# A change to a kernel

A Trainium2 kernel in Tile for eight cores. Each change is traced through the code before it is run; then its result is given, and at the end why.

## The inputs

From the reference program:

~~~python
kernel_name = 'mk_conv_preact_d1_conv_nhwc768_r2_8650c2'
_drawn_inputs = setup_float32
def setup_float32(seed: int=0):
    np.random.seed(seed)
    _w = jnp.asarray
    def _rec_inputs():
        import jax
        import jax.numpy as jnp
        _gk = jax.random.key(0)
        x = -0.0002221 + 1 * jax.random.normal(jax.random.fold_in(_gk, 1), (8, 32, 32, 384), jnp.float32)
        return x
    x = _rec_inputs()
    def _L0_conv_setup():
        import jax, jax.numpy as jnp
        import numpy as np
        DIM = 384
        NUM_BLOCKS = 4
        BLOCK = DIM // NUM_BLOCKS
        SCALE = 0.02
        def _block_mul(t, w):
            return jnp.einsum('...bd,bdk->...bk', t, w)
        key = jax.random.key(0)
        ks = jax.random.split(key, 7)
        x = jax.random.normal(ks[0], (8, 32, 32, DIM), dtype=jnp.float32)
        w1 = SCALE * jax.random.normal(ks[1], (2, NUM_BLOCKS, BLOCK, BLOCK), dtype=jnp.float32)
        b1 = SCALE * jax.random.normal(ks[2], (2, NUM_BLOCKS, BLOCK), dtype=jnp.float32)
        w2 = SCALE * jax.random.normal(ks[3], (2, NUM_BLOCKS, BLOCK, BLOCK), dtype=jnp.float32)
        b2 = SCALE * jax.random.normal(ks[4], (2, NUM_BLOCKS, BLOCK), dtype=jnp.float32)
        lim = 1.0 / np.sqrt(DIM)
        bias_w = jax.random.uniform(ks[5], (DIM, DIM), minval=-lim, maxval=lim, dtype=jnp.float32)
        bias_b = jax.random.uniform(ks[6], (DIM,), minval=-lim, maxval=lim, dtype=jnp.float32)
        return {'x': x, 'w1': w1, 'b1': b1, 'w2': w2, 'b2': b2, 'bias_w': bias_w, 'bias_b': bias_b}
    _L0_conv_all = _L0_conv_setup()
    _L0_conv_in = {k: v for k, v in _L0_conv_all.items() if k in ('w1', 'b1', 'w2', 'b2', 'bias_w', 'bias_b')}
    del _L0_conv_all
    return {'x': x, 'L0_conv_w1': _L0_conv_in['w1'], 'L0_conv_b1': _L0_conv_in['b1'], 'L0_conv_w2': _L0_conv_in['w2'], 'L0_conv_b2': _L0_conv_in['b2'], 'L0_conv_bias_w': _L0_conv_in['bias_w'], 'L0_conv_bias_b': _L0_conv_in['bias_b']}
def setup_float32(seed=0):
    import zlib
    import numpy as np
    out = dict(_drawn_inputs(seed))
    spreads = {}
    factors = {'L0_conv_b1': 8.0}
    for name, (base, spread) in spreads.items():
        noise = np.random.default_rng([zlib.crc32(name.encode()), seed]).standard_normal(out[name].shape)
        drawn = base * np.exp(spread * noise) if base else spread * noise
        out[name] = jnp.asarray(drawn.astype(out[name].dtype))
    for name, factor in factors.items():
        out[name] = (out[name] * factor).astype(out[name].dtype)
    return out
def setup_inputs():
    return {k: jnp.asarray(v).astype(jnp.bfloat16) for k, v in setup_float32(0).items()}
~~~

## The kernel

This version passes the check below.

~~~python
import numpy as np
import ml_dtypes
from concourse import mybir, bass
from concourse.libnrt import PhysicalAddress, get_dma_mask_from_physical, logical_to_physical_core_id
BF = mybir.dt.bfloat16
F32 = mybir.dt.float32
AF = mybir.ActivationFunctionType
ALU = mybir.AluOpType
def input_shard_spec():
    return {"x": (("core_a", "core_b", "hbm"), None, None, None)}
def _tables():
    th = 2 * np.pi / 32
    n = np.arange(32)
    D = np.zeros((4, 32, 16, 4, 2))
    for h4 in range(4):
        for k in range(16):
            D[h4, :, k, h4, 0] = np.cos(th * k * n)
            D[h4, :, k, h4, 1] = -np.sin(th * k * n)
        D[h4, :, 0, h4, 1] = np.cos(np.pi * n)
    D = D.reshape(128, 128)
    I = np.eye(128)
    C = np.cos(th * np.outer(n, n))
    S = np.sin(th * np.outer(n, n))
    G3 = np.zeros((2, 32, 2, 2, 2, 32))
    for k in range(2):
        G3[k, :, 0, 0, k] = C / 32
        G3[k, :, 0, 1, k] = -S / 32
        G3[k, :, 1, 0, k] = S / 32
        G3[k, :, 1, 1, k] = C / 32
    G32 = np.tile(G3[0][:, :, :, 0].reshape(32, 128), (4, 1))
    G3 = G3.reshape(2, 8, 4, 256).transpose(1, 0, 2, 3)
    G3 = np.tile(G3.reshape(64, 256), (2, 1))
    C5 = C.reshape(32, 4, 2, 4) / 32
    S5 = S.reshape(32, 4, 2, 4) / 32
    HA = np.zeros((2, 2, 32, 2, 2, 4, 2, 2, 4, 2))
    for k in range(2):
        for w in range(2):
            HA[k, w, :, k, 0, :, :, w, :, 0] = C5
            HA[k, w, :, k, 1, :, :, w, :, 0] = -S5
            HA[k, w, :, k, 0, :, :, w, :, 1] = S5
            HA[k, w, :, k, 1, :, :, w, :, 1] = C5
    H0 = HA[:, :, :, 0].copy()
    H0[0, 0, :, :, :, :, 0, :, 1] = 0
    HA = HA.reshape(128, 512)
    H0 = H0.reshape(128, 256)
    H16 = np.zeros((128, 4, 2, 2, 4, 2))
    H16[0:32, :, :, 0, :, 1] = C5
    H16[32:64, :, :, 0, :, 1] = -S5
    H16[65, :, :, 0, :, 0] = 1.0
    H16 = H16.reshape(128, 128)
    W7 = np.zeros((4, 2, 2, 4, 2, 2, 2, 4, 32))
    for p in range(8):
        for kk in range(2):
            kw = 2 * p + kk
            re = (1.0 if kw == 0 else 2.0) * np.cos(th * kw * n)
            im = np.cos(np.pi * n) if kw == 0 else -2.0 * np.sin(th * kw * n)
            for h4 in range(4):
                for e in range(2):
                    W7[p % 4, e, kk, h4, 0, p // 4, e, h4] = re
                    W7[p % 4, e, kk, h4, 1, p // 4, e, h4] = im
    W7 = W7.reshape(128, 512)
    WB = np.zeros((128, 4, 32))
    kw = np.arange(1, 16)[:, None]
    WB[66, 0] = 1.0 + 2.0 * np.cos(th * kw * n).sum(0) + np.cos(np.pi * n)
    WB[67, 0] = -2.0 * np.sin(th * kw * n).sum(0)
    WB = WB.reshape(128, 128)
    CB = np.tile(WB[67:68], (128, 1))
    g = np.arange(96) // 12
    A = (g[:, None] == g[None, :]) / 12288.0
    bf = lambda a: np.ascontiguousarray(a).astype(ml_dtypes.bfloat16)
    return (bf(D), bf(I),
            bf(np.concatenate([G3, G32], 1)),
            bf(np.concatenate([HA, H0, H16, WB, W7, CB], 1)), A.astype(np.float32))
def kernel(tc, ins, outs):
    nc = tc.nc
    x = ins["x"]
    out = outs[0]
    tA, tI, tB, tC, tM = _tables()
    dA = nc.inline_tensor(tA, name="tab_a")
    dI = nc.inline_tensor(tI, name="tab_i")
    dB = nc.inline_tensor(tB, name="tab_b")
    dC = nc.inline_tensor(tC, name="tab_c")
    dM = nc.inline_tensor(tM, name="tab_m")
    xv = x.rearrange("b h w c -> (b h w) c").rearrange("(t p) c -> p t c", p=128)
    ov = out.rearrange("b h w c -> (b h w) c").rearrange("(r t p) c -> r p t c", p=128, r=8)
    E = mybir.EngineType
    with tc.sbuf_pool(name="sb", bufs=1) as pool:
        xs = pool.tile([128, 8, 384], BF, name="xs")
        ta = pool.tile([128, 128], BF, name="ta")
        idt = pool.tile([128, 128], BF, name="idt")
        tb = pool.tile([128, 384], BF, name="tb")
        tcc = pool.tile([128, 1664], BF, name="tcc")
        mm = pool.tile([96, 96], F32, name="mm")
        xsq = pool.tile([128, 8, 384], BF, name="xsq")
        w1c = pool.tile([96, 4, 2, 2, 96], BF, name="w1c")
        w2i = pool.tile([128, 3, 96], BF, name="w2i")
        w2n = pool.tile([96, 2, 4, 96], BF, name="w2n")
        w4 = pool.tile([128, 2, 2, 3, 96], BF, name="w4")
        bwn = pool.tile([128, 3, 384], BF, name="bwn")
        b2c = pool.tile([96, 4], BF, name="b2c")
        b2f = pool.tile([96, 4], F32, name="b2f")
        b2k = pool.tile([96, 4, 128], BF, name="b2k")
        scr = pool.tile([128, 2], F32, name="scr")
        eps = pool.tile([128, 1], F32, name="eps")
        ones = pool.tile([128, 1], BF, name="ones")
        wrm = pool.tile([128, 512], BF, name="wrm")
        T24 = pool.tile([128, 4, 96], BF, name="T24")
        gat = pool.tile([128, 8, 8, 384], BF, name="gat")
        osb = pool.tile([128, 8, 384], BF, name="osb")
        Dm = ta[:]
        Id = idt[:]
        G3 = tb[:, 0:256].rearrange("p (i n) -> p i n", i=2)
        G32 = tb[:, 256:384].rearrange("p (i n) -> p i n", i=2)
        HA = tcc[:, 0:512].rearrange("p (k i t m) -> p k i t m", k=2, i=2, t=4)
        H0 = tcc[:, 512:768].rearrange("p (i t m) -> p i t m", i=2, t=4)
        H16 = tcc[:, 768:896].rearrange("p (t m) -> p t m", t=4)
        WB = tcc[:, 896:1024]
        CB = tcc[0:96, 1536:1664]
        W7 = tcc[:, 1024:1536].rearrange("p (q e m) -> p q e m", q=2, e=2)
        nc.vector.memset(wrm[:], 0.0)
        nc.vector.memset(scr[:], 1.0)
        nc.vector.memset(eps[:], 1e-5)
        nc.vector.memset(ones[:], 1.0)
        nc.gpsimd.memset(T24[:], 0.0)
        Y = pool.tile([97, 4, 1024], BF, name="Y")
        Yz = pool.tile([96, 4, 128], BF, name="Yz")
        Y16 = pool.tile([97, 4, 32], BF, name="Y16")
        Yr = Y[0:96].rearrange("p j (a g w h r) -> p j a g w h r", a=8, g=8, w=2, h=4)
        YW = Y[0:96].rearrange("p j (a g e) -> p (j a) g e", a=8, g=8)
        w1s = pool.tile([97, 4, 2, 192], BF, name="w1s")
        w1, w2, b1, b2 = (ins["L0_conv_" + n] for n in ("w1", "w2", "b1", "b2"))
        w2v = w2.rearrange("r b (i j) k -> (b i) r j k", j=3)
        T24f = T24[:].rearrange("p b k -> p (b k)")
        nc.sync.dma_start(out=xs[:, 0:2], in_=xv[:, 0:2])
        nc.scalar.dma_start(out=ta[:], in_=dA[:, :])
        nc.sync.dma_start(out=xs[:, 2:4], in_=xv[:, 2:4])
        nc.scalar.dma_start(out=xs[:, 4:6], in_=xv[:, 4:6])
        nc.sync.dma_start(out=xs[:, 6:8], in_=xv[:, 6:8])
        nc.sync.dma_start(out=w1c[:, :, 0, 1], in_=w1[1].rearrange("b d k -> d b k"))
        nc.sync.dma_start(out=mm[:], in_=dM[:, :])
        nc.sync.dma_start(out=w1c[:, :, 0, 0], in_=w1[0].rearrange("b d k -> d b k"))
        nc.sync.dma_start(out=idt[:], in_=dI[:, :])
        nc.sync.dma_start(out=w2n[:], in_=w2.rearrange("r b d k -> d r b k"))
        nc.sync.dma_start(out=bwn[:], in_=ins["L0_conv_bias_w"].rearrange("(s p) c -> p s c", p=128))
        for r in range(2):
            nc.sync.dma_start(out=w1s[96:97, :, 0, 96 * r:96 * r + 96], in_=b1[r:r + 1])
        nc.sync.dma_start(out=w4[:, 0, 0], in_=w2v[:, 0])
        nc.sync.dma_start(out=w2i[:], in_=w2v[:, 1])
        nc.sync.dma_start(out=tb[:], in_=dB[:, :])
        nc.sync.dma_start(out=tcc[:], in_=dC[:, :])
        nc.sync.dma_start(out=b2c[:], in_=b2[0].rearrange("b k -> k b"))
        nc.sync.dma_start(out=T24f[67:68], in_=b2[1:2].rearrange("r b k -> r (b k)"))
        nc.sync.dma_start(out=T24f[66:67], in_=b2[0:1].rearrange("r b k -> r (b k)"))
        nc.sync.dma_start(out=T24f[65:66], in_=ins["L0_conv_bias_b"].rearrange("(o c) -> o c", o=1))
        nc.scalar.activation(out=scr[:, 1:2], in_=scr[:, 0:1], func=AF.Sqrt)
        nc.vector.memset(Y[96:97], 0.0)
        nc.vector.memset(Y[96:97].rearrange("p j (a g w h r) -> p j a g w h r", a=8, g=8, w=2, h=4)[:, :, :, 0, :, 0, 0], 32.0)
        nc.vector.memset(Y16[96:97], 0.0)
        nc.vector.memset(Y16[96:97, :, 0:1], 32.0)
        w2T = pool.tile([96, 2, 4, 96], BF, name="w2T")
        bwS = pool.tile([96, 4, 384], BF, name="bwS")
        P = [pool.tile([128, 2, 2, 4, 96], BF, name=f"P{g}") for g in range(2)]
        P4 = pool.tile([128, 2, 96], BF, name="P4")
        R = [pool.tile([128, 3, 2, 4, 32], BF, name=f"R{t}") for t in range(4)]
        R4 = pool.tile([128, 3, 2, 32], BF, name="R4")
        T2 = [pool.tile([128, 2, 2, 4, 96], BF, name=f"T2{g}") for g in range(2)]
        U = [pool.tile([128, 2, 384], BF, name=f"U{t}") for t in range(4)]
        dcs = pool.tile([96, 4, 32], F32, name="dcs")
        st = pool.tile([96, 8], F32, name="st")
        nm32 = pool.tile([96, 4], F32, name="nm32")
        m2 = pool.tile([96, 4], F32, name="m2")
        nv = pool.tile([96, 4], F32, name="nv")
        sd = pool.tile([96, 4], F32, name="sd")
        rs = pool.tile([96, 4], F32, name="rs")
        rs32 = pool.tile([96, 4], F32, name="rs32")
        mms = nc.tensor.matmul
        v, s = nc.vector, nc.scalar
        TT = [(0, 1), (2, 3)]
        with tc.manual_schedule(engines={E.PE, E.Activation, E.DVE, E.Pool}):
            def evac(dst, src, eng):
                if eng == 0:
                    s.copy(out=dst, in_=src)
                else:
                    v.tensor_copy(out=dst, in_=src)
            pA = tc.psum_pool(name="pA", bufs=1)
            p1 = tc.psum_pool(name="p1", bufs=1, side="right")
            pool_of = {"a": pA.__enter__()}
            pp = p1.__enter__()
            turn = {"a": 0, "b": 0}
            def ps(tag):
                turn[tag] ^= 1
                return pool_of[tag].tile([128, 2, 512], F32, name="ps" + tag, tag=f"{tag}{1 - turn[tag]}")
            spt = ps("a")
            sp = spt[:, 0]
            for i in range(5):
                mms(spt[:, 1], wrm[:, 0:128], wrm[:], start=True, stop=True)
            mms(sp[0:96, 0:4], wrm[:, 0:96], wrm[:, 0:4], start=True, stop=False)
            pt = [None] * 8
            def D(t):
                if t == 4:
                    pt4 = ps("a")
                    pt[t] = pt4[:, 0]
                else:
                    pt[t] = pp.tile([128, 512], F32, name="pt", tag=f"pt{(0, 1, 2, 3, 0, 0, 1, 2)[t]}")
                for b in range(4):
                    mms(pt[t][0:96, b * 128:(b + 1) * 128], xs[:, t, 96 * b:96 * b + 96], Dm, start=True, stop=True)
            def sq(t, e):
                if e == 0:
                    s.activation(out=xsq[:, t], in_=xs[:, t], func=AF.Square)
                elif e == 1:
                    v.tensor_tensor(out=xsq[:, t], in0=xs[:, t], in1=xs[:, t], op=ALU.mult)
                else:
                    nc.gpsimd.tensor_tensor(out=xsq[:, t], in0=xs[:, t], in1=xs[:, t], op=ALU.mult)
            def sqm(t, stop=False):
                for b in range(4):
                    mms(sp[0:96, b:b + 1], xsq[:, t, 96 * b:96 * b + 96], ones[:], start=False, stop=(stop and b == 3))
            def dc(t, e):
                evac(dcs[:, :, 4 * t:4 * t + 4], pt[t][0:96].rearrange("p (b n) -> p b n", b=4)[:, :, 0:8:2], e)
            def ev(t, e):
                evac(YW[:, :, t], pt[t][0:96].rearrange("p (a e) -> p a e", e=16), e)
            def ev5(k):
                evac(YW[:, 16 * k:16 * k + 16, 5], pt[5][0:96, 256 * k:256 * k + 256].rearrange("p (a e) -> p a e", e=16), 0)
            def add(t, u, eng):
                eng.tensor_tensor(out=xsq[:, t], in0=xsq[:, t], in1=xsq[:, u], op=ALU.add)
            sq(0, 2)
            sq(1, 1)
            D(0)
            sq(2, 2)
            dc(0, 0)
            ev(0, 0)
            D(1)
            sq(3, 1)
            dc(1, 1)
            ev(1, 1)
            D(2)
            sq(4, 2)
            add(0, 2, nc.gpsimd)
            add(1, 3, v)
            dc(2, 0)
            ev(2, 0)
            D(3)
            sq(5, 1)
            sq(7, 1)
            add(5, 7, v)
            dc(3, 1)
            D(4)
            sq(6, 0)
            dc(4, 0)
            ev(4, 0)
            D(5)
            dc(5, 1)
            D(6)
            D(7)
            dc(6, 0)
            ev(6, 0)
            ev5(0)
            dc(7, 1)
            v.tensor_reduce(out=st[:, 0:4], in_=dcs[:], axis=mybir.AxisListType.X, op=ALU.add)
            turn["a"] = 1
            pw = ps("a")
            for t in (1, 4, 5, 6, 0):
                sqm(t, t == 0)
            mn = pp.tile([128, 512], F32, name="pt", tag="pt1")
            mms(mn[0:96, 0:4], mm[:], st[:, 0:4], start=True, stop=True)
            s.copy(out=st[:, 4:8], in_=sp[0:96, 0:4])
            ev(7, 0)
            ev5(1)
            ev(3, 1)
            v.tensor_scalar(out=nm32[:], in0=mn[0:96, 0:4], scalar1=-32.0, scalar2=None, op0=ALU.mult)
            v.scalar_tensor_tensor(out=m2[:], in0=nm32[:], scalar=-1.0 / 32, in1=mn[0:96, 0:4], op0=ALU.mult, op1=ALU.mult)
            v.tensor_scalar(out=w1c[:, :, 1, 0], in0=w1c[:, :, 0, 1], scalar1=-1.0, scalar2=None, op0=ALU.mult)
            mms(sp[0:96, 12:16], mm[:], st[:, 4:8], start=True, stop=True)
            for r in (1, 0):
                for b in range(4):
                    mms(pw[0:96, r, b * 96:(b + 1) * 96], w2n[:, r, b], Id[0:96, 0:96], start=True, stop=True)
            nc.gpsimd.tensor_copy(out=w1c[:, :, 1, 1], in_=w1c[:, :, 0, 0])
            nc.gpsimd.tensor_copy(out=Yz[:], in_=Y[0:96, :, 1:256:2])
            nc.gpsimd.memset(Yz[:].rearrange("p j (a g w h) -> p j a g w h", a=2, g=8, w=2)[:, :, 0, :, 0, :], 0.0)
            pb = [pp.tile([128, 512], F32, name="pt", tag=f"pt{(3, 1, 2, 0)[b]}") for b in range(4)]
            for b in range(4):
                for sc in range(3):
                    mms(pb[b][0:96, sc * 128:(sc + 1) * 128], bwn[:, sc, 96 * b:96 * b + 96], Id, start=True, stop=True)
            for i in range(2):
                mms(pb[i][:, 384:512], wrm[:, 0:128], wrm[:, 0:128], start=True, stop=True)
            v.tensor_tensor(out=nv[:], in0=sp[0:96, 12:16], in1=m2[:], op=ALU.subtract)
            v.tensor_copy(out=w1s[0:96, 0, :, 0:97:96], in_=w1c[:, 0, :, :, 0])
            s.activation(out=sd[:], in_=nv[:], func=AF.Sqrt, bias=eps[0:96])
            s.copy(out=w2T[:, 1], in_=pw[0:96, 1, 0:384].rearrange("p (b k) -> p b k", b=4))
            s.copy(out=w2T[:, 0], in_=pw[0:96, 0, 0:384].rearrange("p (b k) -> p b k", b=4))
            v.reciprocal(out=rs[:], in_=sd[:])
            for b in range(4):
                o, i = w1s[0:96, b].rearrange("p i k -> p (i k)"), w1c[:, b].rearrange("p i r k -> p (i r k)")
                v.tensor_scalar(out=o, in0=i, scalar1=rs[:, b:b + 1], scalar2=None, op0=ALU.mult)
                if b == 0:
                    v.tensor_scalar(out=rs32[:], in0=rs[:], scalar1=1.0 / 32, scalar2=None, op0=ALU.mult)
            for b in (0, 3, 1, 2):
                if b == 3:
                    v.tensor_scalar(out=bwS[:, b], in0=pb[b][0:96, 0:384], scalar1=rs32[:, b:b + 1], scalar2=None,
                                    op0=ALU.mult)
                else:
                    s.mul(out=bwS[:, b], in_=pb[b][0:96, 0:384], mul=rs32[:, b:b + 1])
            p1.__exit__(None, None, None)
            p2 = tc.psum_pool(name="p2", bufs=1, side="right")
            pool_of["b"] = p2.__enter__()
            for b in range(4):
                nc.gpsimd.tensor_scalar(out=Yr[:, b, 0, :, 0, :, 0], in0=Yr[:, b, 0, :, 0, :, 0], scalar1=nm32[:, b:b + 1],
                                        scalar2=None, op0=ALU.add)
            nc.gpsimd.tensor_copy(out=Y16[0:96].rearrange("p j (g h) -> p j g h", g=8), in_=Yr[:, :, 0, :, 0, :, 1])
            nc.gpsimd.tensor_scalar(out=w4[:, 1, 0], in0=w2i[:], scalar1=-1.0, scalar2=None, op0=ALU.mult)
            nc.gpsimd.tensor_copy(out=b2f[:], in_=b2c[:])
            for b in range(4):
                nc.gpsimd.tensor_scalar(out=b2k[:, b], in0=CB, scalar1=b2f[:, b:b + 1], scalar2=None, op0=ALU.mult)
            def W2(pr, r, js):
                for i, j in enumerate(js):
                    for b in range(4):
                        mms(pr[32 * b:32 * b + 32, i, 384:480], w2T[:, r[i], b, j:j + 94:3], w2n[:, 1, b],
                            start=True, stop=True)
            def S2(g):
                pr = [ps("ab"[g]), ps("ab"[g])]
                if g == 0:
                    W2(pr[0], (1, 1), (0, 1))
                else:
                    W2(pr[0], (0, 0), (0, 1))
                    W2(pr[1], (0, 1), (2, 2))
                for b in range(4):
                    for i, t in reversed(list(enumerate(TT[g]))):
                        o = pr[b // 2][:, b % 2, 192 * i:192 * i + 192]
                        mms(o, Y[:, b, 256 * t:256 * t + 256:2], w1s[:, b, 0], start=True, stop=False)
                        mms(o, Yz[:, b] if t == 0 else Y[0:96, b, 256 * t + 1:256 * t + 256:2], w1s[0:96, b, 1],
                            start=False, stop=True)
                    if g == 0 and b == 3:
                        for r in range(2):
                            for c in range(4):
                                lo, hi = 32 * c, 32 * c + 32
                                mms(pr[1][lo:hi, r, 384:480], Y16[:, c], w1s[:, c, 0, 96 * r:96 * r + 96], start=True, stop=True,
                                    tile_position=(0, lo))
                    if b % 2:
                        k = b // 2
                        evac(P[g][:, :, :, 2 * k:2 * k + 2].rearrange("p t r b k -> p b (t r) k"),
                             pr[k][:, :, 0:384].rearrange("p b (a k) -> p b a k", a=4), k)
                if g == 0:
                    evac(P4[:], pr[1][:, :, 384:480], 1)
                    s.mul(out=w4[:, 1, 1, 0:2], in_=pr[0][:, :, 384:480], mul=-1.0)
                    nc.gpsimd.tensor_tensor(out=w4[:, 1, 1, 0:2], in0=w4[:, 1, 1, 0:2], in1=w4[:, 0, 0, 0:2], op=ALU.add)
                else:
                    s.copy(out=w4[:, 0, 1, 0:2], in_=pr[0][:, :, 384:480])
                    v.tensor_copy(out=w4[:, 0, 1, 2], in_=pr[1][:, 0, 384:480])
                    v.scalar_tensor_tensor(out=w4[:, 1, 1, 2], in0=pr[1][:, 1, 384:480], scalar=-1.0, in1=w4[:, 0, 0, 2],
                                           op0=ALU.mult, op1=ALU.add)
            def S3(g):
                pr = [ps("ab"[g]), ps("ab"[g])]
                if g == 1:
                    for j in range(3):
                        for ri in range(2):
                            for b in range(4):
                                lo, hi = 32 * b, 32 * b + 32
                                o = pr[0][lo:hi, j // 2, 384 + 64 * (j % 2):448 + 64 * (j % 2)]
                                mms(o, P4[lo:hi, ri, j:j + 94:3],
                                    G32[lo:hi, ri],
                                    start=(ri == 0), stop=(ri == 1), tile_position=(lo, lo))
                for i in range(2):
                    for j in range(3):
                        for ri in range(2):
                            for k in range(2):
                                lo, hi = 64 * k, 64 * k + 64
                                mms(pr[i][:, k, j * 128:(j + 1) * 128],
                                    P[g][lo:hi, i, ri].rearrange("p b k -> p (b k)")[:, j:j + 382:3], G3[lo:hi, ri],
                                    start=(ri == 0), stop=(ri == 1), tile_position=(lo, 0))
                if g == 1:
                    s.activation(out=R4[:, 0:2].rearrange("p j r n -> p (j r n)"), in_=pr[0][:, 0, 384:512], func=AF.Relu)
                    s.activation(out=R4[:, 2].rearrange("p r n -> p (r n)"), in_=pr[0][:, 1, 384:448], func=AF.Relu)
                for i, t in enumerate(TT[g]):
                    src = pr[i][:, :, 0:384].rearrange("p k (a n) -> p k a n", a=6)
                    dst = R[t][:].rearrange("p j r (k w) n -> p k (j r) (w n)", k=2)
                    if i == 0:
                        s.activation(out=dst, in_=src, func=AF.Relu)
                    else:
                        v.tensor_scalar(out=dst, in0=src, scalar1=0.0, scalar2=None, op0=ALU.max)
            def S4(g):
                pr = [ps("ab"[g]), ps("ab"[g])]
                for i, t in enumerate(TT[g]):
                    for j in range(3):
                        for ri in range(2):
                            for b in range(4):
                                lo, hi = 32 * b, 32 * b + 32
                                mms(pr[b // 2][:, b % 2, 192 * i:192 * i + 192], R[t][lo:hi, j, ri].rearrange("p g k -> p (g k)"),
                                    w4[lo:hi, ri, :, j], start=(j == 0 and ri == 0), stop=(j == 2 and ri == 1),
                                    tile_position=(lo, 0))
                for k in range(2):
                    evac(T2[g][:, :, :, 2 * k:2 * k + 2].rearrange("p t r b k -> p b (t r) k"),
                         pr[k][:, :, 0:384].rearrange("p b (a k) -> p b a k", a=4), k)
            S2(0)
            S2(1)
            S3(0)
            S3(1)
            S4(0)
            S4(1)
            pA.__exit__(None, None, None)
            p3 = tc.psum_pool(name="p3", bufs=1)
            pu = p3.__enter__()
            p2.__exit__(None, None, None)
            p4 = tc.psum_pool(name="p4", bufs=1, side="right")
            po_pool = p4.__enter__()
            up = {}
            def bias(TP, q):
                u = up[TP, q] = pu.tile([128, 512], F32, name="pu", tag=f"u{2 * (TP % 2) + q}")
                for b in range(4):
                    for i in range(4):
                        o = 128 * (4 * q + i) + 32 * TP
                        mms(u[32 * i:32 * i + 32, 0:384], Y[0:96, b, o:o + 32], bwS[:, b], start=(b == 0), stop=False,
                            tile_position=(0, 32 * i))
            def S4k():
                k4 = [pu.tile([128, 512], F32, name="pu", tag=f"u{2 + b}") for b in range(2)]
                k4 += [po_pool.tile([128, 512], F32, name="po", tag=f"o{2 + b}") for b in range(2)]
                for j in range(3):
                    for ri in range(2):
                        for r in range(2):
                            for b in range(4):
                                lo, hi = 32 * b, 32 * b + 32
                                mms(k4[b][32 * r:32 * r + 32, 0:96], R4[lo:hi, j, ri], w4[lo:hi, ri, r, j],
                                    start=(j == 0 and ri == 0), stop=(j == 2 and ri == 1), tile_position=(lo, 32 * r))
                s.copy(out=T24[0:64, 0], in_=k4[0][0:64, 0:96])
                s.copy(out=T24[0:64, 1], in_=k4[1][0:64, 0:96])
                v.tensor_copy(out=T24[0:64, 2], in_=k4[2][0:64, 0:96])
                v.tensor_copy(out=T24[0:64, 3], in_=k4[3][0:64, 0:96])
            def S5(TP, q):
                u = up[TP, q]
                for ri in range(2):
                    for i in range(4):
                        p = 4 * q + i
                        t, k = p // 2, p % 2
                        g = 0 if t in TT[0] else 1
                        mms(u[32 * i:32 * i + 32, 0:384], H0[:, ri, TP] if p == 0 else HA[:, k, ri, TP],
                            T2[g][:, TT[g].index(t), ri].rearrange("p b k -> p (b k)"),
                            start=False, stop=(ri == 1 and p > 0), tile_position=(0, 32 * i))
                if q == 0:
                    mms(u[0:32, 0:384], H16[:, TP], T24f, start=False, stop=True, tile_position=(0, 0))
                evac(U[TP][:, q], u[:, 0:384], q)
            def S7(TP):
                po = [po_pool.tile([128, 512], F32, name="po", tag=f"o{2 * (TP % 2) + e}") for e in range(2)]
                if TP == 0:
                    mms(po[0][:, 0:384], WB, T24f, start=True, stop=False)
                    for b in range(4):
                        mms(po[0][:, 96 * b:96 * b + 96], b2k[:, b], w2n[:, 1, b], start=False, stop=False)
                for q, e in ((1, 0), (0, 0), (1, 1), (0, 1)):
                    mms(po[e][:, 0:384], W7[:, q, e], U[TP][:, q], start=(q == 1 and TP + e > 0), stop=(q == 0))
                    if q == 0:
                        v.tensor_tensor(out=osb[:, 2 * TP + e], in0=po[e][:, 0:384], in1=xs[:, 2 * TP + e, 0:384], op=ALU.add)
            bias(0, 1)
            bias(0, 0)
            S4k()
            S5(0, 1)
            S5(0, 0)
            for TP in range(4):
                if 0 < TP < 3:
                    bias(TP + 1, 1)
                S7(TP)
                if TP < 3:
                    if TP == 0:
                        bias(1, 1)
                    S5(TP + 1, 1)
                    bias(TP + 1, 0)
                    S5(TP + 1, 0)
            p3.__exit__(None, None, None)
            p4.__exit__(None, None, None)
        with tc.collective(replica_groups=[list(range(8))], shared_outs=[gat[:]], sems=8) as cc:
            for arm in tc.SwitchCoreId([E.Pool, E.SP]):
                rank = arm.logical % 8
                node = arm.node_id_4
                phys = lambda lg: logical_to_physical_core_id(lg, node, trn_type="TRN2")
                root = phys(arm.logical - rank)
                if rank:
                    dst = PhysicalAddress.from_phys(root, node_id=node)
                    mask = get_dma_mask_from_physical(arm.pa.phys, root)
                    for T in range(8):
                        cc.remote_dma(gat[:, T, rank], osb[:, T], remote_sem=cc.sems[T],
                                      pid=dst.pnc, routing_id=dst.rid, dma_engine_mask=mask)
                else:
                    cc.wait_entry_barrier(synchronizes=[gat[:]])
                    inc = sum(bin(get_dma_mask_from_physical(phys(arm.logical + r), root)).count("1") for r in range(1, 8))
                    for T in range(8):
                        nc.sync.dma_start(out=ov[0][:, T], in_=osb[:, T])
                        if T % 2:
                            for T1 in (T - 1, T):
                                cc.wait_inc(cc.sems[T1], inc, acquire=[gat[:, T1]])
                                nc.sync.dma_start(out=ov[1:8, :, T1].rearrange("r p c -> p r c"), in_=gat[:, T1, 1:8])
~~~

## The check

Each version is built for the chip and then run in the instruction-level simulator with its race detector on. The run must end, and the outputs must be finite and agree with the reference within bounds. A version can fail by a data race, a semaphore race, a deadlock, NaN or inf, wrong values, a read of memory that it has not written, or a refusal by the build. The simulator fills memory that was never written with NaN and refuses most reads of bytes that still belong to an earlier tile. Tile gives a tile its slot at its first write; tiles of one tag take their slots in the order in which the code first writes them, while other ready work may be reordered; a deadlock over slots is found when the kernel is built. The race detector takes semaphore waits and drains, with what follows from them, as order. Queue order serves between TensorE's matmuls and transposes, except in the row-tile case below; on another engine it does not order a compute instruction's write after an earlier compute instruction's read, whatever the distance. It also counts as data races, when nothing orders them, two engines on one PSUM bank and 32-partition quadrant, reads included; two matmuls from different row tiles of one tiling mode into one bank and quadrant; and two Pool instructions in which different Q7 cores both read or both write the same 16 partitions, the cores being counted from each operand's start partition. A wait on an engine's compute instruction covers its earlier compute instructions. Most reads of SBUF or PSUM bytes last written under another tensor's name are refused, padding included.

## Change 1, to the kernel above

~~~diff
--- before.py
+++ after.py
@@ -175,7 +175,7 @@
         rs32 = pool.tile([96, 4], F32, name="rs32")
         mms = nc.tensor.matmul
         v, s = nc.vector, nc.scalar
-        TT = [(0, 1), (2, 3)]
+        TT = [(2, 3), (0, 1)]
         with tc.manual_schedule(engines={E.PE, E.Activation, E.DVE, E.Pool}):
             def evac(dst, src, eng):
                 if eng == 0:
@@ -233,7 +233,6 @@
             dc(1, 1)
             ev(1, 1)
             D(2)
-            sq(4, 2)
             add(0, 2, nc.gpsimd)
             add(1, 3, v)
             dc(2, 0)
@@ -241,6 +240,7 @@
             D(3)
             sq(5, 1)
             sq(7, 1)
+            sq(4, 1)
             add(5, 7, v)
             dc(3, 1)
             D(4)
@@ -250,30 +250,31 @@
             D(5)
             dc(5, 1)
             D(6)
+            sqm(1)
             D(7)
             dc(6, 0)
+            dc(7, 0)
             ev(6, 0)
-            ev5(0)
-            dc(7, 1)
             v.tensor_reduce(out=st[:, 0:4], in_=dcs[:], axis=mybir.AxisListType.X, op=ALU.add)
             turn["a"] = 1
             pw = ps("a")
-            for t in (1, 4, 5, 6, 0):
-                sqm(t, t == 0)
+            for t in (0, 6, 4, 5):
+                sqm(t, t == 5)
             mn = pp.tile([128, 512], F32, name="pt", tag="pt1")
             mms(mn[0:96, 0:4], mm[:], st[:, 0:4], start=True, stop=True)
             s.copy(out=st[:, 4:8], in_=sp[0:96, 0:4])
-            ev(7, 0)
-            ev5(1)
+            ev5(0)
             ev(3, 1)
             v.tensor_scalar(out=nm32[:], in0=mn[0:96, 0:4], scalar1=-32.0, scalar2=None, op0=ALU.mult)
-            v.scalar_tensor_tensor(out=m2[:], in0=nm32[:], scalar=-1.0 / 32, in1=mn[0:96, 0:4], op0=ALU.mult, op1=ALU.mult)
+            s.activation(out=m2[:], in_=mn[0:96, 0:4], func=AF.Square)
+            ev5(1)
             v.tensor_scalar(out=w1c[:, :, 1, 0], in0=w1c[:, :, 0, 1], scalar1=-1.0, scalar2=None, op0=ALU.mult)
             mms(sp[0:96, 12:16], mm[:], st[:, 4:8], start=True, stop=True)
             for r in (1, 0):
                 for b in range(4):
                     mms(pw[0:96, r, b * 96:(b + 1) * 96], w2n[:, r, b], Id[0:96, 0:96], start=True, stop=True)
             nc.gpsimd.tensor_copy(out=w1c[:, :, 1, 1], in_=w1c[:, :, 0, 0])
+            nc.gpsimd.tensor_copy(out=Y16[0:96].rearrange("p j (g h) -> p j g h", g=8), in_=Yr[:, :, 0, :, 0, :, 1])
             nc.gpsimd.tensor_copy(out=Yz[:], in_=Y[0:96, :, 1:256:2])
             nc.gpsimd.memset(Yz[:].rearrange("p j (a g w h) -> p j a g w h", a=2, g=8, w=2)[:, :, 0, :, 0, :], 0.0)
             pb = [pp.tile([128, 512], F32, name="pt", tag=f"pt{(3, 1, 2, 0)[b]}") for b in range(4)]
@@ -285,12 +286,13 @@
             v.tensor_tensor(out=nv[:], in0=sp[0:96, 12:16], in1=m2[:], op=ALU.subtract)
             v.tensor_copy(out=w1s[0:96, 0, :, 0:97:96], in_=w1c[:, 0, :, :, 0])
             s.activation(out=sd[:], in_=nv[:], func=AF.Sqrt, bias=eps[0:96])
+            ev(7, 0)
             s.copy(out=w2T[:, 1], in_=pw[0:96, 1, 0:384].rearrange("p (b k) -> p b k", b=4))
             s.copy(out=w2T[:, 0], in_=pw[0:96, 0, 0:384].rearrange("p (b k) -> p b k", b=4))
             v.reciprocal(out=rs[:], in_=sd[:])
             for b in range(4):
-                o, i = w1s[0:96, b].rearrange("p i k -> p (i k)"), w1c[:, b].rearrange("p i r k -> p (i r k)")
-                v.tensor_scalar(out=o, in0=i, scalar1=rs[:, b:b + 1], scalar2=None, op0=ALU.mult)
+                for i in range(2) if b == 0 else (slice(0, 2),):
+                    v.tensor_scalar(out=w1s[0:96, b, i].rearrange("p i (r k) -> p i r k", r=2) if b else w1s[0:96, b, i].rearrange("p (r k) -> p r k", r=2), in0=w1c[:, b, i], scalar1=rs[:, b:b + 1], scalar2=None, op0=ALU.mult)
                 if b == 0:
                     v.tensor_scalar(out=rs32[:], in0=rs[:], scalar1=1.0 / 32, scalar2=None, op0=ALU.mult)
             for b in (0, 3, 1, 2):
@@ -305,7 +307,6 @@
             for b in range(4):
                 nc.gpsimd.tensor_scalar(out=Yr[:, b, 0, :, 0, :, 0], in0=Yr[:, b, 0, :, 0, :, 0], scalar1=nm32[:, b:b + 1],
                                         scalar2=None, op0=ALU.add)
-            nc.gpsimd.tensor_copy(out=Y16[0:96].rearrange("p j (g h) -> p j g h", g=8), in_=Yr[:, :, 0, :, 0, :, 1])
             nc.gpsimd.tensor_scalar(out=w4[:, 1, 0], in0=w2i[:], scalar1=-1.0, scalar2=None, op0=ALU.mult)
             nc.gpsimd.tensor_copy(out=b2f[:], in_=b2c[:])
             for b in range(4):
@@ -317,9 +318,7 @@
                             start=True, stop=True)
             def S2(g):
                 pr = [ps("ab"[g]), ps("ab"[g])]
-                if g == 0:
-                    W2(pr[0], (1, 1), (0, 1))
-                else:
+                if g == 1:
                     W2(pr[0], (0, 0), (0, 1))
                     W2(pr[1], (0, 1), (2, 2))
                 for b in range(4):
@@ -334,6 +333,8 @@
                                 lo, hi = 32 * c, 32 * c + 32
                                 mms(pr[1][lo:hi, r, 384:480], Y16[:, c], w1s[:, c, 0, 96 * r:96 * r + 96], start=True, stop=True,
                                     tile_position=(0, lo))
+                    if g == 0 and b == 1:
+                        W2(pr[0], (1, 1), (0, 1))
                     if b % 2:
                         k = b // 2
                         evac(P[g][:, :, :, 2 * k:2 * k + 2].rearrange("p t r b k -> p b (t r) k"),
~~~

### Trace

1. The hunks, in order.
- `TT` becomes `[(2, 3), (0, 1)]`. It steers S2 to S5, `P`, `T2` and `R`.
- `sq(4, 2)` on Pool becomes `sq(4, 1)` on DVE, after `sq(7, 1)`; it writes `xsq[:, 4]`.
- `sqm(1)` moves between `D(6)` and `D(7)`. The rest run as 0, 6, 4, 5, with stop on 5 (`sp`, tag a0).
- `dc(7)` goes to ScalarE. `ev5(0)`, `ev5(1)` and `ev(7, 0)` move later, and `ev(7, 0)` now follows the `sd` activation (PSUM tags pt0 and pt2, tile `Y`).
- `m2` becomes a ScalarE Square of `mn`.
- The Pool copy into `Y16` moves up, before the `Yz` copy.
- The `w1s` scaling for b == 0 is split in two, and the operand views change.
- `W2` for g == 0 runs after b == 1 instead of first (`pr[0]`, columns 384:480).

2. `TT`. Does any code assume that group 0 holds tiles 0 and 1? S2 takes `Yz[:, b] if t == 0`, which keys on t. The Nyquist block keys on `g == 0 and b == 3` and reads `Y16`, which does not depend on the group. S3 writes `R[t]` by t. S4 writes `T2[g]` at position i, and S5 recovers it with `g = 0 if t in TT[0] else 1` and `TT[g].index(t)`: p=0 gives t=0, g=1, index 0; p=4 gives t=2, g=0, index 0; p=7 gives t=3, g=0, index 1. Consistent. `P4` is written in S2(0) and read in S3(1).

3. Sums of squares. `add(1, 3, v)` precedes `sqm(1)`. The terms are 1 (with 3), 0 (with 2), 6, 4 and 5 (with 7), so all eight tiles are counted once. The opening `mms(sp[0:96, 0:4], ..., start=True, stop=False)` clears the bank's bits and writes zeros; the later start=False matmuls add. The other `start=True` matmuls between go to other banks: `spt[:, 1]` ran earlier, `D(t)` uses pt tags, and pt4 is tag a1. Closed.

4. `m2`. The old value is (-32·mn)(-1/32)·mn = mn². Square of `mn` gives the same. ScalarE and DVE both read the `mn` bank; Tile serialises two engines on one bank of a tensor. `nv` reads `m2` later in the code. Closed.

5. `w1s` split. For b == 0, output `w1s[0:96, 0, i]` is 192 columns viewed as [96, 2, 96], and `w1c[:, 0, i]` is [96, 2, 96]. For other b the slice gives [96, 2, 2, 96] on both sides. Both are bf16 in SBUF with an fp32 [96, 1] scalar. Legal and equal in value.

6. `W2` in S2(0). `pr[0]` columns 384:480 of both banks get start=True matmuls after the b = 0 and b = 1 groups have ended with stop=True. The Trainium skill's PSUM page says such a start clears bits and not data, so columns 0:384 survive. The evacuation of `pr[0]` comes after in the code. `s.mul(out=w4[:, 1, 1, 0:2], ...)` reads the columns later still. Closed.

7. Slots after the move of `ev(7, 0)`. Tags by t are `(0, 1, 2, 3, 0, 0, 1, 2)`, so pt[7] holds pt2. `pb` tags are (3, 1, 2, 0), so `pb[2]` wants pt2, and its first write precedes `ev(7, 0)` in the code. Does that close a cycle? `pb[2]` waits for `ev(7, 0)`. On ScalarE that follows `sd`, which needs `nv`, which needs `mms(sp[0:96, 12:16], ...)`, and that matmul stands before every `pb` matmul on TensorE. The `w2T` copies behind it need only `pw`, also earlier. No cycle. `pb[3]` on pt0 waits for `ev5(1)`, which is earlier in the code.

8. Contents of `Y` at the moved Pool copies. `ev(t, e)` writes `YW[:, :, t]`, where `YW` splits 1024 columns as a=8, g=8, e=16; so t = 7 writes columns 128a + 112 to 128a + 127 for every a and j, partitions 0 to 95. The order of the code is now:
- `nc.gpsimd.tensor_copy(out=Y16[0:96]..., in_=Yr[:, :, 0, :, 0, :, 1])`
- `nc.gpsimd.tensor_copy(out=Yz[:], in_=Y[0:96, :, 1:256:2])`
- the `pb` matmuls, `nv`, `w1s`, `sd`
- `ev(7, 0)`

Does either copy read group 7? `Yr` with a=0 and all g takes, within each 16-column block, w=0, r=1: columns 16g + 1, 3, 5, 7. For g=7 these are 113, 115, 117, 119. The `Yz` copy reads odd columns 1 to 255, so also 113 to 127 and 241 to 255.

9. Does another line write those bytes earlier? The memsets on `Y` touch `Y[96:97]` only. `ev(0)`, `ev(1)`, `ev(2)`, `ev(3)`, `ev(4)`, `ev5`, `ev(6)` write groups 0 to 6. The Pool `tensor_scalar` on `Yr[:, b, 0, :, 0, :, 0]` is later and covers even columns. So group 7 in partitions 0 to 95 has no writer before these reads.

10. Can scheduling put `ev(7, 0)` first? Tile takes dependences from the order in which the code makes accesses. The copies come first, so `ev(7, 0)` gets a write-after-read edge and waits for them. That rules out a data race and fixes the bad order on every schedule. The memset after the `Yz` copy zeroes only a=0, w=0 of `Yz` and leaves, for example, column 121 (w=1) and 241 of group 7.

11. Consequence. `Y16` feeds the Nyquist matmuls `mms(pr[1][lo:hi, r, 384:480], Y16[:, c], ...)`, and `Yz` feeds S2(1) at t == 0. Both carry never-written data (NaN in the simulator) if the run is let past the read. The matmuls that read `Y` itself in S2 come after `ev(7, 0)` and are fine.

12. Remaining places. `dc(7, 0)` precedes the `tensor_reduce` of `dcs`. `ev(6, 0)` precedes the `mn` reuse of pt1. `Y16` reads r=1 columns, which the later `nm32` add (r=0) does not change, so moving it across that add is harmless in itself. The tail and the collective are untouched.

13. Weighing. One fault is certain on every schedule: the Pool copies into `Y16` and `Yz` read group 7 of `Y` before `ev(7, 0)` first writes it. The `Y16` copy meets it first. The forecast is a read of never-written memory; NaN further on is the same fault seen later and is the nearest alternative label.

Verdict before the run: it reads memory that it has not written, or goes out of bounds (chance of passing: 3 in 100).

### Result

The version read memory that it had not written, or went out of bounds.

~~~text
concourse.bass_interp.WorkerFailure: Worker process crashed during simulation: 1 (exit code 1), 2 (exit code 1), 3 (exit code 1), 4 (exit code 1), 5 (exit code 1), 6 (exit code 1), 7 (exit code 1), 8 (exit code 1)
Worker 1 raised RuntimeError: Attempt to read data for sbuf tensor Y_124 (id: 28) accessed memory that's partially uninitialized
(The other workers' errors are in this exception's `raised`, and on stderr.)
~~~

## Trying a fix

Steps 8 to 11 found this fault: tensor `Y_124` in Worker 1's message is `Y`, whose group 7 the `Y16` and `Yz` copies read before `ev(7, 0)`. The repair must put that write first; moving the Pool readers keeps the evacuation late as intended.

~~~diff
--- before.py
+++ after.py
@@ -275,7 +275,4 @@
                     mms(pw[0:96, r, b * 96:(b + 1) * 96], w2n[:, r, b], Id[0:96, 0:96], start=True, stop=True)
             nc.gpsimd.tensor_copy(out=w1c[:, :, 1, 1], in_=w1c[:, :, 0, 0])
-            nc.gpsimd.tensor_copy(out=Y16[0:96].rearrange("p j (g h) -> p j g h", g=8), in_=Yr[:, :, 0, :, 0, :, 1])
-            nc.gpsimd.tensor_copy(out=Yz[:], in_=Y[0:96, :, 1:256:2])
-            nc.gpsimd.memset(Yz[:].rearrange("p j (a g w h) -> p j a g w h", a=2, g=8, w=2)[:, :, 0, :, 0, :], 0.0)
             pb = [pp.tile([128, 512], F32, name="pt", tag=f"pt{(3, 1, 2, 0)[b]}") for b in range(4)]
             for b in range(4):
@@ -288,4 +285,7 @@
             s.activation(out=sd[:], in_=nv[:], func=AF.Sqrt, bias=eps[0:96])
             ev(7, 0)
+            nc.gpsimd.tensor_copy(out=Y16[0:96].rearrange("p j (g h) -> p j g h", g=8), in_=Yr[:, :, 0, :, 0, :, 1])
+            nc.gpsimd.tensor_copy(out=Yz[:], in_=Y[0:96, :, 1:256:2])
+            nc.gpsimd.memset(Yz[:].rearrange("p j (a g w h) -> p j a g w h", a=2, g=8, w=2)[:, :, 0, :, 0, :], 0.0)
             s.copy(out=w2T[:, 1], in_=pw[0:96, 1, 0:384].rearrange("p (b k) -> p b k", b=4))
             s.copy(out=w2T[:, 0], in_=pw[0:96, 0, 0:384].rearrange("p (b k) -> p b k", b=4))
~~~

All eight groups of `Y` are now written before the two copies, which still precede the `nm32` adds and S2. Tile gives them read-after-write edges on `ev(7, 0)`. The Pool work waits for ScalarE, but neither `nv` nor `sd` needs these copies, and the `w1c` copy stays earlier, so no cycle arises. The remaining risk is a second fault hidden behind the first, in the `W2` move or the swapped groups; the trace found those equal. Chance of passing: 89 in 100.

The patched version passed the check.

The pass confirms that the late place of `ev(7, 0)` was harmless once its Pool readers followed it, and that the `W2` move, the swapped `TT` and the `sqm` order brought no failure in the simulator; the patched version was not run on a chip. The patch cures the fault. It gives up the early start of the `Y16` and `Yz` copies. Moving `ev(7, 0)` back above them is another place to mend.

## Why change 1 failed

The rule comes from the check: no read of memory that the version has not written. Dependences follow code order, so a reader placed before the first writer stays before it on every schedule.

In the passing kernel `ev(7, 0)` stood right after the `st` copy, ahead of the `Yz` copy, and the `Y16` copy came after the pool `p1` closed.

By the code a chip would be harmed: whatever bytes `Y` held would enter `Y16` and `Yz`, and so the matmuls.

The trace in hindsight. Steps 8 to 10 decided it, and they hold on recounting. Step 13's claim that the `Y16` copy meets the fault first fits the Pool order, but the message names only `Y`. What steps 2 to 7 closed for `TT`, `m2`, `w1s`, `W2` and the slots stands unchanged in the patched version, whose pass bears out those closings in the simulator. Step 11's NaN further on was not reached, since the run stopped at the read.

To carry over. When a change moves the evacuation that first writes one slice of a tile, list every strided reader of that slice and check that each still comes after it in code order. A dependence tracker only preserves the order it is given.
